# Reordering of small Vector-engine steps in the two layer norms and the hidden quantisation, with their waits

A Trainium2 kernel in raw Bass, reviewed for correctness before it was run.

## The reference

~~~python
import numpy as np
import jax
import jax.numpy as jnp
def _softmax(x, axis=-1):
    return jax.nn.softmax(x, axis=axis)
def _gelu(x):
    return jax.nn.gelu(x, approximate=True)
def _silu(x):
    return jax.nn.silu(x)
def _sigmoid(x):
    return jax.nn.sigmoid(x)
def _layernorm(x, axis=-1, eps=1e-05):
    m = jnp.mean(x, axis=axis, keepdims=True)
    v = jnp.var(x, axis=axis, keepdims=True)
    return (x - m) / jnp.sqrt(v + eps)
def _scatter_add(tgt, idx, src, axis=0):
    return tgt.at[idx].add(src)
def _segment_sum(src, seg, n):
    return jax.ops.segment_sum(src, seg, n)
kernel_name = 'mk_xattn_ffn_d1_seqx_r8_e0f634'
def setup_inputs(seed: int=0):
    np.random.seed(seed)
    _w = jnp.asarray
    def _rec_inputs():
        import jax
        import jax.numpy as jnp
        _rk = jax.random.key(seed)
        x = -0.0002928 + 1 * jax.random.normal(jax.random.fold_in(_rk, 1), (128, 64, 128), jnp.float32)
        _lenS = 64 - jax.random.randint(jax.random.fold_in(_rk, 7), (128,), 0, max(1, 64 // 4) + 1, jnp.int32)
        _lenS2 = 64 - jax.random.randint(jax.random.fold_in(_rk, 8), (128,), 0, max(1, 64 // 4) + 1, jnp.int32)
        _ctx_1024P = jax.random.normal(jax.random.fold_in(_rk, 11), (128, 16, 128), jnp.float32)
        _ctx_1024c = jax.random.dirichlet(jax.random.fold_in(_rk, 511), 0.3 * jnp.ones((16,), jnp.float32), (128, 64))
        _ctx_1024t = jnp.einsum('bsk,bkd->bsd', _ctx_1024c, _ctx_1024P)
        _ctx_1024t = _ctx_1024t * jax.lax.rsqrt(jnp.mean(jnp.square(_ctx_1024t)) + 1e-12) * 0.953939
        ctx_1024 = -1.39393e-06 + 0.999914 * (_ctx_1024t + 0.3 * jax.random.normal(jax.random.fold_in(_rk, 611), (128, 64, 128), jnp.float32))
        _validS = jnp.arange(64)[None, :] < _lenS[:, None]
        _validS2 = jnp.arange(64)[None, :] < _lenS2[:, None]
        _causal = jnp.tril(jnp.ones((64, 64), dtype=bool))
        mask_BxS2_bf0 = jnp.logical_not(jnp.ones((128, 64), dtype=bool))
        return (x, ctx_1024, mask_BxS2_bf0)
    x, ctx_1024, mask_BxS2_bf0 = _rec_inputs()
    def _L0_xattn_setup():
        import jax, jax.numpy as jnp
        import numpy as np
        DIM = 128
        HEADS = 16
        DIM_HEAD = 64
        INNER = HEADS * DIM_HEAD
        B, N = (2, 256)
        SCALE = DIM_HEAD ** (-0.5)
        key = jax.random.key(seed)
        ks = jax.random.split(key, 9)
        s_in = 1.0 / np.sqrt(DIM)
        s_inner = 1.0 / np.sqrt(INNER)
        return {'q': jax.random.normal(ks[0], (B, N, DIM), jnp.float32), 'k': jax.random.normal(ks[1], (B, N, DIM), jnp.float32), 'v': jax.random.normal(ks[2], (B, N, DIM), jnp.float32), 'Wq': jax.random.normal(ks[3], (DIM, INNER), jnp.float32) * s_in, 'Wk': jax.random.normal(ks[4], (DIM, INNER), jnp.float32) * s_in, 'Wv': jax.random.normal(ks[5], (DIM, INNER), jnp.float32) * s_in, 'Wo': jax.random.normal(ks[6], (INNER, DIM), jnp.float32) * s_inner, 'bo': jax.random.normal(ks[7], (DIM,), jnp.float32) * s_inner, 'mask': jnp.zeros((B, N), dtype=bool)}
    _L0_xattn_all = _L0_xattn_setup()
    _L0_xattn_in = {k: v for k, v in _L0_xattn_all.items() if k in ('Wq', 'Wk', 'Wv', 'Wo', 'bo')}
    del _L0_xattn_all
    def _L0_ffn_setup():
        import jax, jax.numpy as jnp
        import numpy as np
        HIDDEN = 128
        INNER = 512
        def _weight_quant(w):
            scale = 1.0 / jnp.clip(jnp.mean(jnp.abs(w)), 1e-05)
            wq = jnp.clip(jnp.round(w * scale), -1.0, 1.0) / scale
            return w + jax.lax.stop_gradient(wq - w)
        def _act_quant(x):
            scale = 127.0 / jnp.clip(jnp.max(jnp.abs(x), axis=-1, keepdims=True), 1e-05)
            xq = jnp.clip(jnp.round(x * scale), -128.0, 127.0) / scale
            return x + jax.lax.stop_gradient(xq - x)
        def _bitlinear(x, w):
            return jnp.einsum('bsi,oi->bso', _act_quant(x), _weight_quant(w))
        key = jax.random.key(seed)
        k0, k1, k2, k3 = jax.random.split(key, 4)
        x = jax.random.normal(k0, (4, 256, HIDDEN), dtype=jnp.float32)
        w_gate = jax.random.normal(k1, (INNER, HIDDEN), dtype=jnp.float32) / np.sqrt(HIDDEN)
        w_up = jax.random.normal(k2, (INNER, HIDDEN), dtype=jnp.float32) / np.sqrt(HIDDEN)
        w_down = jax.random.normal(k3, (HIDDEN, INNER), dtype=jnp.float32) / np.sqrt(INNER)
        return {'x': x, 'w_gate': w_gate, 'w_up': w_up, 'w_down': w_down}
    _L0_ffn_all = _L0_ffn_setup()
    _L0_ffn_in = {k: v for k, v in _L0_ffn_all.items() if k in ('w_gate', 'w_up', 'w_down')}
    del _L0_ffn_all
    return {'x': x, 'ctx_1024': ctx_1024, 'mask_BxS2_bf0': mask_BxS2_bf0, 'L0_xattn_Wq': _L0_xattn_in['Wq'], 'L0_xattn_Wk': _L0_xattn_in['Wk'], 'L0_xattn_Wv': _L0_xattn_in['Wv'], 'L0_xattn_Wo': _L0_xattn_in['Wo'], 'L0_xattn_bo': _L0_xattn_in['bo'], 'L0_ffn_w_gate': _L0_ffn_in['w_gate'], 'L0_ffn_w_up': _L0_ffn_in['w_up'], 'L0_ffn_w_down': _L0_ffn_in['w_down']}
def reference(x, ctx_1024, mask_BxS2_bf0, L0_xattn_Wq, L0_xattn_Wk, L0_xattn_Wv, L0_xattn_Wo, L0_xattn_bo, L0_ffn_w_gate, L0_ffn_w_up, L0_ffn_w_down):
    import jax
    import jax.numpy as jnp
    def _L0_xattn_ref(q, k, v, Wq, Wk, Wv, Wo, bo, mask):
        import jax, jax.numpy as jnp
        import numpy as np
        DIM = 128
        HEADS = 16
        DIM_HEAD = 64
        INNER = HEADS * DIM_HEAD
        B, N = (2, 256)
        SCALE = DIM_HEAD ** (-0.5)
        b, n, _ = q.shape
        h, d = (HEADS, DIM_HEAD)
        def split_heads(x):
            return x.reshape(b, n, h, d).transpose(0, 2, 1, 3)
        qh = split_heads(q @ Wq)
        kh = split_heads(k @ Wk)
        vh = split_heads(v @ Wv)
        dots = jnp.einsum('bhid,bhjd->bhij', qh, kh) * SCALE
        mask_value = -jnp.finfo(dots.dtype).max
        dots = jnp.where(mask[:, None, None, :], mask_value, dots)
        causal = jnp.triu(jnp.ones((n, n), dtype=bool), k=1)
        dots = jnp.where(causal[None, None, :, :], mask_value, dots)
        attn = jax.nn.softmax(dots, axis=-1)
        out = jnp.einsum('bhij,bhjd->bhid', attn, vh)
        out = out.transpose(0, 2, 1, 3).reshape(b, n, h * d)
        return out @ Wo + bo
    def _L0_ffn_ref(x, w_gate, w_up, w_down):
        import jax, jax.numpy as jnp
        import numpy as np
        HIDDEN = 128
        INNER = 512
        def _weight_quant(w):
            scale = 1.0 / jnp.clip(jnp.mean(jnp.abs(w)), 1e-05)
            wq = jnp.clip(jnp.round(w * scale), -1.0, 1.0) / scale
            return w + jax.lax.stop_gradient(wq - w)
        def _act_quant(x):
            scale = 127.0 / jnp.clip(jnp.max(jnp.abs(x), axis=-1, keepdims=True), 1e-05)
            xq = jnp.clip(jnp.round(x * scale), -128.0, 127.0) / scale
            return x + jax.lax.stop_gradient(xq - x)
        def _bitlinear(x, w):
            return jnp.einsum('bsi,oi->bso', _act_quant(x), _weight_quant(w))
        gate = jax.nn.silu(_bitlinear(x, w_gate))
        up = _bitlinear(x, w_up)
        return _bitlinear(gate * up, w_down)
    x = x + _L0_xattn_ref(_layernorm(x, axis=-1), ctx_1024, ctx_1024, L0_xattn_Wq, L0_xattn_Wk, L0_xattn_Wv, L0_xattn_Wo, L0_xattn_bo, mask_BxS2_bf0)
    x = x + _L0_ffn_ref(_layernorm(x, axis=-1), L0_ffn_w_gate, L0_ffn_w_up, L0_ffn_w_down)
    return x
_drawn_inputs = setup_inputs
def setup_inputs(seed=0):
    import zlib
    import numpy as np
    out = dict(_drawn_inputs(seed))
    spreads = {}
    factors = {}
    for name, (base, spread) in spreads.items():
        noise = np.random.default_rng([zlib.crc32(name.encode()), seed]).standard_normal(out[name].shape)
        drawn = base * np.exp(spread * noise) if base else spread * noise
        out[name] = jnp.asarray(drawn.astype(out[name].dtype))
    for name, factor in factors.items():
        out[name] = (out[name] * factor).astype(out[name].dtype)
    return out
~~~

## The kernel before

This version passed the check below.

~~~python
import math
from contextlib import ExitStack
import numpy as np
import concourse.bass as bass
from concourse import mybir
F32 = mybir.dt.float32
F32R = mybir.dt.float32r
BF16 = mybir.dt.bfloat16
U8 = mybir.dt.uint8
ALU = mybir.AluOpType
ACT = mybir.ActivationFunctionType
AX = mybir.AxisListType.X
P = 128
FLT_MAX = float(np.finfo(np.float32).max)
ROUND = 1.5 * 2.0**23
EPS_LN = 1e-5
EPS_Q = 1e-5
QMAX = 127.0
def build(nc, x, ctx, mask, wq, wk, wv, wo, bo, w_gate, w_up, w_down, ident, causal, chooser, out):
    B, S, D = x.shape
    INNER = wq.shape[1]
    DH = 64
    H = INNER // DH
    HP = H // 2
    F = w_gate.shape[0]
    FB = F // P
    PAIRS = B * S // P
    GP = 4
    GROUPS = PAIRS // GP
    BODY = 2 * GP
    BODIES = PAIRS // BODY
    BANK = 512
    SCALE = DH ** -0.5
    assert D == P and 2 * S == P and H == 16 and PAIRS % BODY == 0 and F == BANK
    tok = lambda a: a.rearrange("b s d -> (b s) d").rearrange("(g q p) d -> g p q d", q=GP, p=P)
    x_g, ctx_g, out_g = tok(x), tok(ctx), tok(out)
    with ExitStack() as es:
        sb = lambda name, shape, dt=F32: es.enter_context(nc.sbuf_tensor(name, shape, dt))
        sem = lambda name: es.enter_context(nc.semaphore(name))
        ps = lambda name, n: es.enter_context(nc.psum_tensor(name, [P, n * BANK], F32))
        ps_s = ps("ps_s", 2)
        ps_kv = ps("ps_kv", 2)
        ps_a = ps("ps_a", 1)
        ps_b = ps("ps_b", 1)
        ps_g = ps("ps_g", 1)
        ps_u = ps("ps_u", 1)
        id_sb = sb("id_sb", [P, P])
        causal_sb = sb("causal_sb", [P, S])
        bo_sb = sb("bo_sb", [P, D])
        m_hi = sb("m_hi", [P, 2, HP, D], F32R)
        m_lo = sb("m_lo", [P, 2, HP, D], F32R)
        n_sb = sb("n_sb", [P, 2, HP, D])
        wg_t = sb("wg_t", [P, F], BF16)
        wu_t = sb("wu_t", [P, F], BF16)
        wd_t = sb("wd_t", [P, FB, D], BF16)
        ws = sb("ws", [P, 3])
        ws_rec = sb("ws_rec", [P, 3])
        ws_half = sb("ws_half", [P, 1])
        neg_half = sb("neg_half", [P, 1])
        neg_round = sb("neg_round", [P, 1])
        bias_sb = sb("bias_sb", [P, PAIRS, S])
        ctx_in = [sb(f"ctx_in{i}", [P, GP, D]) for i in range(2)]
        x_in = [sb(f"x_in{i}", [P, GP, D]) for i in range(2)]
        x_res = [sb(f"x_res{i}", [P, GP, D]) for i in range(2)]
        xn = [sb(f"xn{i}", [P, GP, D]) for i in range(2)]
        ctx_t = [sb(f"ctx_t{i}", [P, GP * P]) for i in range(2)]
        xn_t = [sb(f"xn_t{i}", [P, GP * P]) for i in range(2)]
        ct_hi = sb("ct_hi", [P, GP * P], F32R)
        ct_lo = sb("ct_lo", [P, GP * P], F32R)
        kp = [sb(f"kp{i}", [P, H, GP * P]) for i in range(2)]
        x1 = [sb(f"x1_{i}", [P, GP, D]) for i in range(2)]
        vp = [sb(f"vp{i}", [P, 2, HP, D]) for i in range(2)]
        prob = [sb(f"prob{i}", [P, H, S]) for i in range(2)]
        prob_t = sb("prob_t", [P, HP, P])
        row_max = [sb(f"row_max{i}", [P, H]) for i in range(2)]
        row_sum = sb("row_sum", [P, H])
        row_rec = [sb(f"row_rec{i}", [P, H]) for i in range(2)]
        st1, mv1, ve1, rs1 = sb("st1", [P, 6]), sb("mv1", [P, 2]), sb("ve1", [P, 1]), sb("rs1", [P, 1])
        st2, mv2, ve2, rs2 = sb("st2", [P, 6]), sb("mv2", [P, 2]), sb("ve2", [P, 1]), sb("rs2", [P, 1])
        xn2 = sb("xn2", [P, D])
        xq = sb("xq", [P, D])
        xq_t = sb("xq_t", [P, P], BF16)
        amax2, clip2, qs2 = sb("amax2", [P, 1]), sb("clip2", [P, 1]), sb("qs2", [P, 1])
        g_half = sb("g_half", [P, 4])
        h_scale = sb("h_scale", [P, 4])
        o_scale = sb("o_scale", [P, 4])
        tanh_sb = sb("tanh_sb", [P, F])
        gated = sb("gated", [P, F])
        hid = sb("hid", [P, F])
        hid_q = sb("hid_q", [P, F])
        hid_t = sb("hid_t", [P, FB, P], BF16)
        amax3, clip3, rec3, qs3 = (sb(n, [P, 1]) for n in ("amax3", "clip3", "rec3", "qs3"))
        scratch = kp[1][:, :, :].rearrange("p a b -> p (a b)")
        cut = lambda i, n=1024: scratch[:, i * 1024:i * 1024 + n]
        w_raw = [cut(0), cut(1), cut(2)]
        w_t = [cut(3 + i).rearrange("p (a d) -> p a d", d=D) for i in range(3)]
        wo_sb = cut(6).rearrange("p (a d) -> p a d", d=D)
        f_raw = kp[0][:, :, :].rearrange("p a b -> p (a b)")[:, 0:3 * F].rearrange("p (w f) -> p w f", w=3)
        tern = [hid, hid_q, gated]
        ones_sb = xn2
        f_sum = row_sum
        mask_u8 = sb("mask_u8", [2, PAIRS * S], U8)
        mask_bf = sb("mask_bf", [2, PAIRS * S], BF16)
        choose_f = sb("choose_f", [2, P])
        choose = sb("choose", [2, P], BF16)
        wqkv_in, wo_in, ffn_in, id_in, mask_in, small_in = (sem(n) for n in (
            "wqkv_in", "wo_in", "ffn_in", "id_in", "mask_in", "small_in"))
        ctx_loaded = [sem(f"ctx_loaded{i}") for i in range(2)]
        x_loaded = [sem(f"x_loaded{i}") for i in range(2)]
        xres_loaded = [sem(f"xres_loaded{i}") for i in range(2)]
        stored = [sem(f"stored{i}") for i in range(2)]
        const_set, absum_done, mean_ready, mean_done, tern_step = (sem(n) for n in (
            "const_set", "absum_done", "mean_ready", "mean_done", "tern_step"))
        wt_ready, wt_act, wt_dve, tern_t, tern_evac = (sem(n) for n in (
            "wt_ready", "wt_act", "wt_dve", "tern_t", "tern_evac"))
        m_ready, m_hi_done, m_lo_done, n_ready, n_done = (sem(n) for n in (
            "m_ready", "m_hi_done", "m_lo_done", "n_ready", "n_done"))
        mask_step, maskrow_ready, bias_done = sem("mask_step"), sem("maskrow_ready"), sem("bias_done")
        ctxt_ready, xnt_ready, k_ready, v_ready, scores_ready = (sem(n) for n in (
            "ctxt_ready", "xnt_ready", "k_ready", "v_ready", "scores_ready"))
        pt_ready, attn_ready, xqt_ready, gate_ready, up_ready, ht_ready, down_ready = (sem(n) for n in (
            "pt_ready", "attn_ready", "xqt_ready", "gate_ready", "up_ready", "ht_ready", "down_ready"))
        ctxt_evac, xnt_evac, k_evac, v_evac, pt_evac, xqt_evac, ht_evac, exp_done, tanh_done = (sem(n) for n in (
            "ctxt_evac", "xnt_evac", "k_evac", "v_evac", "pt_evac", "xqt_evac", "ht_evac", "exp_done", "tanh_done"))
        ctlo_ready, biased, max_done, sum_step, ln1_step, xn_ready = (sem(n) for n in (
            "ctlo_ready", "biased", "max_done", "sum_step", "ln1_step", "xn_ready"))
        x1_done, ln2_step, xq_ready, h_step, hq_ready, x2_done = (sem(n) for n in (
            "x1_done", "ln2_step", "xq_ready", "h_step", "hq_ready", "x2_done"))
        shifted, normed, rstd1_done, rstd2_done, xres_ready = (sem(n) for n in (
            "shifted", "normed", "rstd1_done", "rstd2_done", "xres_ready"))
        LN1_STEPS, LN2_STEPS, H_STEPS = 3, 9, 7
        def live(it, c, back=0):
            return not isinstance(it, int) or 0 <= BODY * it + c - back < PAIRS
        def group_ahead(it, c, n):
            return not isinstance(it, int) or 2 * it + c // GP + n < GROUPS
        def slots(eng, slot, tail):
            for c in range(BODY):
                slot(0, c)
            with eng.Fori(1, BODIES - 1) as it:
                for c in range(BODY):
                    slot(it, c)
            for c in range(BODY + tail):
                slot(BODIES - 1, c)
        block = es.enter_context(nc.Block())
        @block.sync
        def _(sp):
            sp.dma_start(id_sb[:], ident).then_inc(id_in, 16)
            for w, dst in zip((wq, wk, wv), w_raw):
                sp.dma_start(dst, w).then_inc(wqkv_in, 16)
            for w, t in enumerate((w_gate, w_up)):
                sp.dma_start(f_raw[:, w, :].rearrange("p (a d) -> p a d", d=D),
                             t.rearrange("(a p) d -> p a d", p=P)).then_inc(ffn_in, 16)
            sp.dma_start(f_raw[:, 2, :], w_down).then_inc(ffn_in, 16)
            sp.dma_start(wo_sb, wo.rearrange("(a p) e -> p a e", p=P)).then_inc(wo_in, 16)
            for g in range(2):
                sp.dma_start(x_in[g][:], x_g[g]).then_inc(x_loaded[g], 16)
                sp.dma_start(ctx_in[g][:], ctx_g[g]).then_inc(ctx_loaded[g], 16)
            sp.dma_start(mask_u8[:, :].rearrange("b (p j) -> b p j", j=S),
                         mask.rearrange("(p b) j -> b p j", b=2)).then_inc(mask_in, 16)
            sp.dma_start(causal_sb[:], causal).then_inc(small_in, 16)
            sp.dma_start(choose_f[:], chooser).then_inc(small_in, 16)
            sp.dma_start(bo_sb[:], bo.rearrange("(o d) -> o d", o=1).broadcast_to([P, D])).then_inc(small_in, 16)
            sp.dma_start(x_res[0][:], x_g[0]).then_inc(xres_loaded[0], 16)
            def group(it, par):
                g = 2 * it + par
                dyn = lambda v, k: v[g + k] if isinstance(it, int) else v[bass.ds(g + k, 1)].rearrange(
                    "o p q d -> (o p) q d")
                if group_ahead(it, par * GP, 2):
                    sp.wait_ge(xn_ready, GP * g + GP)
                    sp.dma_start(x_in[par][:], dyn(x_g, 2)).then_inc(x_loaded[par], 16)
                    sp.wait_ge(ctxt_ready, g + 1)
                    sp.dma_start(ctx_in[par][:], dyn(ctx_g, 2)).then_inc(ctx_loaded[par], 16)
                if group_ahead(it, par * GP, 1):
                    if not isinstance(it, int) or g:
                        sp.wait_ge(x1_done, GP * g)
                    sp.dma_start(x_res[1 - par][:], dyn(x_g, 1)).then_inc(xres_loaded[1 - par], 16)
                if not isinstance(it, int) or g:
                    sp.wait_ge(x2_done, GP * g)
                    sp.dma_start(dyn(out_g, -1), x1[1 - par][:]).then_inc(stored[1 - par], 16)
            for par in range(2):
                group(0, par)
            with sp.Fori(1, BODIES - 1) as it:
                for par in range(2):
                    group(it, par)
            for par in range(2):
                group(BODIES - 1, par)
            sp.wait_ge(x2_done, PAIRS)
            sp.dma_start(out_g[GROUPS - 1], x1[1][:]).then_inc(stored[1], 16)
            for i in range(2):
                sp.wait_ge(stored[i], 16 * BODIES)
        @block.tensor
        def _(pe):
            mm = nc.tensor.matmul
            banks = [ps_s[:, 0:BANK], ps_s[:, BANK:], ps_kv[:, 0:BANK], ps_kv[:, BANK:],
                     ps_a[:, :], ps_b[:, :], ps_g[:, :], ps_u[:, :]]
            pe.wait_ge(id_in, 16)
            pe.wait_ge(wqkv_in, 48)
            for w in range(3):
                for half in range(2):
                    for k in range(4):
                        a = 4 * half + k
                        t = nc.tensor.transpose(banks[2 * w + half][:, k * P:(k + 1) * P],
                                                w_raw[w][:, a * P:(a + 1) * P], id_sb[:])
                    t.then_inc(wt_ready, 1)
            pe.wait_ge(absum_done, 3)
            pe.wait_ge(const_set, 3)
            mm(ps_g[:, 0:3], ones_sb[:], f_sum[:, 0:3], start=True, stop=True).then_inc(mean_ready, 1)
            for w in range(3):
                pe.wait_ge(tern_step, 3 * w + 3)
                if w == 0:
                    pe.wait_ge(mean_done, 1)
                if w == 2:
                    pe.wait_ge(tern_evac, 1)
                dst = (ps_g, ps_u, ps_g)[w]
                for k in range(4):
                    t = nc.tensor.transpose(dst[:, k * P:(k + 1) * P], tern[w][:, k * P:(k + 1) * P], id_sb[:])
                t.then_inc(tern_t, 1)
            pe.wait_ge(wt_act, 3)
            pe.wait_ge(wt_dve, 3)
            for par in range(2):
                r = slice(DH * par, DH * par + DH)
                for half in range(2):
                    for k in range(4):
                        a = 4 * half + k
                        t = mm(banks[2 * par + half][:, k * P:(k + 1) * P], w_t[1][r, a, :], w_t[0][r, a, :],
                               start=True, stop=True)
                    t.then_inc(m_ready, 1)
            pe.wait_ge(wo_in, 16)
            pe.wait_ge(tern_evac, 3)
            for par in range(2):
                r = slice(DH * par, DH * par + DH)
                for half in range(2):
                    for k in range(4):
                        a = 4 * half + k
                        t = mm(banks[4 + 2 * par + half][:, k * P:(k + 1) * P], w_t[2][r, a, :], wo_sb[r, a, :],
                               start=True, stop=True)
                    t.then_inc(n_ready, 1)
            pe.wait_ge(mask_step, 2)
            for k in range(8):
                if k < 4:
                    pe.wait_ge(m_lo_done, k + 1)
                else:
                    pe.wait_ge(n_done, k - 3)
                mm(banks[k], choose[:], mask_bf[:, k * BANK:(k + 1) * BANK],
                   start=True, stop=True).then_inc(maskrow_ready, 1)
            def transpose_group(par, first):
                for src, dst, done in ((ctx_in, ps_b, ctxt_ready), (xn, ps_a, xnt_ready)):
                    if src is xn:
                        pe.wait_ge(xn_ready, first[0])
                        if first[1] is not None:
                            pe.wait_ge(x1_done, first[1])
                    for k in range(GP):
                        t = nc.tensor.transpose(dst[:, k * P:(k + 1) * P], src[par][:, k, :], id_sb[:])
                    t.then_inc(done, 1)
            def k_unit(h, bank):
                dst = ps_kv[:, bank * BANK:(bank + 1) * BANK]
                hi, lo = m_hi[:, h % 2, h // 2, :], m_lo[:, h % 2, h // 2, :]
                mm(dst, hi, ct_hi[:], start=True, stop=False)
                mm(dst, hi, ct_lo[:], start=False, stop=False)
                mm(dst, lo, ct_hi[:], start=False, stop=True).then_inc(k_ready, 1)
            pe.wait_ge(bias_done, 8)
            pe.wait_ge(ctx_loaded[0], 16)
            transpose_group(0, (GP, None))
            pe.wait_ge(ctxt_evac, 2)
            pe.wait_ge(ctlo_ready, 1)
            for h in range(H):
                if h >= 2:
                    pe.wait_ge(k_evac, h - 1)
                k_unit(h, h % 2)
            def slot(it, c):
                s = BODY * it + c
                g, q, par = 2 * it + c // GP, c % GP, c // GP % 2
                if live(it, c) and q == 0 and group_ahead(it, c, 1):
                    pe.wait_ge(ctx_loaded[1 - par], 16 * (it + par + 1))
                    if live(it, c, 3):
                        pe.wait_ge(ht_evac, s - 2)
                    transpose_group(1 - par, (GP * g + 2 * GP, s - 1 if live(it, c, 2) else None))
                if live(it, c):
                    if q == 0:
                        pe.wait_ge(k_evac, 16 * g + 16)
                        pe.wait_ge(xnt_evac, g + 1)
                    if live(it, c, 1):
                        pe.wait_ge(biased, s)
                    for half in range(2):
                        for b in range(2):
                            cols = slice(q * P + b * S, q * P + b * S + S)
                            t = mm(ps_s[b * S:(b + 1) * S, half * BANK:(half + 1) * BANK], xn_t[par][:, cols],
                                   kp[par][:, half * 8:half * 8 + 8, cols], start=True, stop=True)
                    t.then_inc(scores_ready, 1)
                if live(it, c, 3):
                    pe.wait_ge(ht_evac, s - 2)
                    for k in range(FB):
                        t = mm(ps_g[:, 0:D], hid_t[:, k, :], wd_t[:, k, :], start=(k == 0), stop=(k == FB - 1))
                    t.then_inc(down_ready, 1)
                if live(it, c, 2):
                    if q == 0 and live(it, c) and group_ahead(it, c, 1):
                        pe.wait_ge(ctxt_evac, 2 * g + 4)
                    pe.wait_ge(xq_ready, s - 1)
                    nc.tensor.transpose(ps_b[:, 0:P], xq[:], id_sb[:]).then_inc(xqt_ready, 1)
                if live(it, c, 1):
                    pe.wait_ge(normed, s)
                    if q == 0 and live(it, c) and group_ahead(it, c, 1):
                        pe.wait_ge(xnt_evac, g + 2)
                    if live(it, c, 2):
                        pe.wait_ge(x1_done, s - 1)
                    for half, dst in enumerate((ps_a, ps_b)):
                        if half and live(it, c, 2):
                            pe.wait_ge(xqt_evac, s - 1)
                        for k in range(4):
                            a = 4 * half + k
                            t = nc.tensor.transpose(
                                dst[:, k * P:(k + 1) * P],
                                prob[(c - 1) % 2][:, 2 * a:2 * a + 2, :].rearrange("p h j -> p (h j)"), id_sb[:])
                        t.then_inc(pt_ready, 1)
                if live(it, c):
                    for u in range(4):
                        b, half = u // 2, u % 2
                        if u >= 2:
                            pe.wait_ge(v_evac, 4 * s + u - 1)
                        elif isinstance(it, int) and s > PAIRS - GP:
                            pe.wait_ge(v_evac, 4 * s + u - 1)
                        else:
                            pe.wait_ge(k_evac, 16 + 4 * s + u - 1)
                        for h2 in range(2):
                            t = mm(ps_kv[h2 * S:(h2 + 1) * S, (u % 2) * BANK:(u % 2 + 1) * BANK],
                                   ctx_t[par][:, q * P + b * S:q * P + b * S + S],
                                   n_sb[:, h2, 4 * half:4 * half + 4, :].rearrange("p a e -> p (a e)"),
                                   start=True, stop=True)
                        t.then_inc(v_ready, 1)
                if live(it, c, 2):
                    pe.wait_ge(xqt_evac, s - 1)
                    if live(it, c, 3):
                        pe.wait_ge(x2_done, s - 2)
                    mm(ps_g[:, :], xq_t[:], wg_t[:], start=True, stop=True).then_inc(gate_ready, 1)
                    mm(ps_u[:, :], xq_t[:], wu_t[:], start=True, stop=True).then_inc(up_ready, 1)
                if live(it, c, 1):
                    pe.wait_ge(pt_evac, 2 * s)
                    pe.wait_ge(v_evac, 4 * s)
                    for a in range(HP):
                        for b in range(2):
                            t = mm(ps_a[b * S:(b + 1) * S, 0:D], prob_t[:, a, b * S:(b + 1) * S],
                                   vp[(c - 1) % 2][:, b, a, :], start=(a == 0), stop=(a == HP - 1))
                    t.then_inc(attn_ready, 1)
                if live(it, c) and group_ahead(it, c, 1):
                    if q == 0:
                        pe.wait_ge(ctlo_ready, g + 2)
                    for u in range(4):
                        if u < 2:
                            pe.wait_ge(v_evac, 4 * s + 3 + u)
                        else:
                            pe.wait_ge(k_evac, 16 + 4 * s + u - 1)
                        k_unit(4 * q + u, u % 2)
                if live(it, c, 2):
                    pe.wait_ge(hq_ready, s - 1)
                    for k in range(FB):
                        t = nc.tensor.transpose(ps_b[:, k * P:(k + 1) * P], hid_q[:, k * P:(k + 1) * P], id_sb[:])
                    t.then_inc(ht_ready, 1)
            slots(pe, slot, 4 - 1)
        @block.scalar
        def _(act):
            copy = lambda dst, src, **kw: nc.scalar.activation(dst, src, ACT.Copy, **kw)
            banks = [ps_s[:, 0:BANK], ps_s[:, BANK:], ps_kv[:, 0:BANK], ps_kv[:, BANK:],
                     ps_a[:, :], ps_b[:, :], ps_g[:, :], ps_u[:, :]]
            flat = lambda t: t.rearrange("p a d -> p (a d)")
            for w in range(3):
                act.wait_ge(wt_ready, 2 * w + 1)
                copy(flat(w_t[w][:, 0:4, :]), banks[2 * w]).then_inc(wt_act, 1)
            for w, dst in enumerate((wg_t[:, :], wu_t[:, :], flat(wd_t[:, :, :]))):
                act.wait_ge(tern_t, w + 1)
                copy(dst, (ps_g, ps_u, ps_g)[w][:, :]).then_inc(tern_evac, 1)
            for k in range(4):
                act.wait_ge(m_ready, k + 1)
                copy(flat(m_hi[:, k // 2, 4 * (k % 2):4 * (k % 2) + 4, :]), banks[k], scale=SCALE).then_inc(m_hi_done, 1)
            for k in range(4):
                act.wait_ge(n_ready, k + 1)
                copy(flat(n_sb[:, k // 2, 4 * (k % 2):4 * (k % 2) + 4, :]), banks[4 + k]).then_inc(n_done, 1)
            def take_group(par, g):
                act.wait_ge(ctxt_ready, g + 1)
                copy(ctx_t[par][:], ps_b[:, :]).then_inc(ctxt_evac, 1)
                copy(ct_hi[:], ps_b[:, :]).then_inc(ctxt_evac, 1)
                act.wait_ge(xnt_ready, g + 1)
                copy(xn_t[par][:], ps_a[:, :]).then_inc(xnt_evac, 1)
            def take_k(par, h, n, bank):
                act.wait_ge(k_ready, n)
                copy(kp[par][:, h, :], ps_kv[:, bank * BANK:(bank + 1) * BANK]).then_inc(k_evac, 1)
            take_group(0, 0)
            for h in range(H):
                take_k(0, h, h + 1, h % 2)
            def slot(it, c):
                s = BODY * it + c
                g, q, par = 2 * it + c // GP, c % GP, c // GP % 2
                if live(it, c) and q == 0 and group_ahead(it, c, 1):
                    take_group(1 - par, g + 1)
                if live(it, c, 2):
                    act.wait_ge(xqt_ready, s - 1)
                    nc.scalar.activation(xq_t[:], ps_b[:, 0:P], ACT.Identity, bias=neg_round[:]).then_inc(xqt_evac, 1)
                if live(it, c, 1):
                    for half, src in enumerate((ps_a, ps_b)):
                        act.wait_ge(pt_ready, 2 * s - 1 + half)
                        copy(flat(prob_t[:, 4 * half:4 * half + 4, :]), src[:, :]).then_inc(pt_evac, 1)
                if live(it, c):
                    for u in range(4):
                        b, half = u // 2, u % 2
                        act.wait_ge(v_ready, 4 * s + u + 1)
                        copy(flat(vp[c % 2][:, b, 4 * half:4 * half + 4, :]),
                             ps_kv[:, (u % 2) * BANK:(u % 2 + 1) * BANK]).then_inc(v_evac, 1)
                    act.wait_ge(shifted, s + 1)
                    nc.scalar.activation(prob[c % 2][:], prob[c % 2][:], ACT.Exp).then_inc(exp_done, 1)
                if live(it, c, 2):
                    act.wait_ge(gate_ready, s - 1)
                    act.wait_ge(ln2_step, LN2_STEPS * (s - 1))
                    nc.scalar.activation(tanh_sb[:], ps_g[:, :], ACT.Tanh,
                                         scale=g_half[:, (c - 2) % 4:(c - 2) % 4 + 1]).then_inc(tanh_done, 1)
                if live(it, c) and group_ahead(it, c, 1):
                    for u in range(4):
                        take_k(1 - par, 4 * q + u, 16 + 4 * s + u + 1, u % 2)
                if live(it, c, 2):
                    act.wait_ge(ht_ready, s - 1)
                    nc.scalar.activation(flat(hid_t[:, :, :]), ps_b[:, :], ACT.Identity,
                                         bias=neg_round[:]).then_inc(ht_evac, 1)
            slots(act, slot, 3)
        @block.vector
        def _(dve):
            v = nc.vector
            v.memset(ones_sb[:], 1.0).then_inc(const_set, 1)
            v.memset(neg_half[:], -0.5).then_inc(const_set, 1)
            v.memset(neg_round[:], -ROUND).then_inc(const_set, 1)
            dve.wait_ge(ffn_in, 48)
            for w in range(3):
                v.tensor_reduce(f_sum[:, w:w + 1], f_raw[:, w, :], AX, ALU.add,
                                apply_absolute_value=True).then_inc(absum_done, 1)
            banks = [ps_s[:, 0:BANK], ps_s[:, BANK:], ps_kv[:, 0:BANK], ps_kv[:, BANK:],
                     ps_a[:, :], ps_b[:, :], ps_g[:, :], ps_u[:, :]]
            flat = lambda t: t.rearrange("p a d -> p (a d)")
            for w in range(3):
                dve.wait_ge(wt_ready, 2 * w + 2)
                v.tensor_copy(flat(w_t[w][:, 4:8, :]), banks[2 * w + 1]).then_inc(wt_dve, 1)
            dve.wait_ge(mean_ready, 1)
            v.tensor_scalar(ws[:], ps_g[:, 0:3], 1.0 / (F * D), EPS_Q, ALU.mult, ALU.max).then_inc(mean_done, 1)
            dve.wait_ge(mean_done, 1)
            v.reciprocal(ws_rec[:], ws[:]).then_inc(mean_done, 1)
            v.tensor_scalar(ws_half[:], ws[:, 0:1], 0.5, None, ALU.mult).then_inc(mean_done, 1)
            dve.wait_ge(mean_done, 3)
            for w in range(3):
                v.tensor_scalar(tern[w][:], f_raw[:, w, :], ws_rec[:, w:w + 1], ROUND,
                                ALU.mult, ALU.add).then_inc(tern_step, 1)
                dve.wait_ge(tern_step, 3 * w + 1)
                v.tensor_scalar(tern[w][:], tern[w][:], ROUND, 1.0, ALU.subtract, ALU.min).then_inc(tern_step, 1)
                dve.wait_ge(tern_step, 3 * w + 2)
                v.tensor_scalar(tern[w][:], tern[w][:], -1.0, None, ALU.max).then_inc(tern_step, 1)
            dve.wait_ge(mask_in, 16)
            dve.wait_ge(small_in, 48)
            v.tensor_copy(mask_bf[:], mask_u8[:]).then_inc(mask_step, 1)
            v.tensor_copy(choose[:], choose_f[:]).then_inc(mask_step, 1)
            for k in range(4):
                dve.wait_ge(m_hi_done, k + 1)
                v.scalar_tensor_tensor(flat(m_lo[:, k // 2, 4 * (k % 2):4 * (k % 2) + 4, :]), banks[k], SCALE,
                                       flat(m_hi[:, k // 2, 4 * (k % 2):4 * (k % 2) + 4, :]).bitcast(F32),
                                       ALU.mult, ALU.subtract).then_inc(m_lo_done, 1)
            def ln1_stats(par, q, t, first):
                if first is not None:
                    dve.wait_ge(x_loaded[par], first)
                v.bn_stats(st1[:], x_in[par][:, q, :]).then_inc(ln1_step, 1)
                dve.wait_ge(ln1_step, LN1_STEPS * t + 1)
                dve.wait_ge(const_set, 3)
                v.bn_aggr(mv1[:], st1[:]).then_inc(ln1_step, 1)
                dve.wait_ge(ln1_step, LN1_STEPS * t + 2)
                v.tensor_scalar(ve1[:], mv1[:, 1:2], EPS_LN, None, ALU.add).then_inc(ln1_step, 1)
            def ln1_apply(par, q, t):
                dve.wait_ge(rstd1_done, t + 1)
                v.tensor_scalar(xn[par][:, q, :], x_in[par][:, q, :], mv1[:, 0:1], rs1[:],
                                ALU.subtract, ALU.mult).then_inc(xn_ready, 1)
            def split_ctx(par, g):
                dve.wait_ge(ctxt_evac, 2 * g + 2)
                v.tensor_tensor(ct_lo[:], ctx_t[par][:], ct_hi[:].bitcast(F32), ALU.subtract).then_inc(ctlo_ready, 1)
            for t in range(GP):
                ln1_stats(0, t, t, 16 if t == 0 else None)
                ln1_apply(0, t, t)
            for k in range(8):
                dve.wait_ge(maskrow_ready, k + 1)
                n = BANK // S
                v.scalar_tensor_tensor(bias_sb[:, k * n:(k + 1) * n, :],
                                       banks[k].rearrange("p (n j) -> p n j", j=S), -FLT_MAX,
                                       causal_sb[:].rearrange("p (o j) -> p o j", o=1).broadcast_to([P, n, S]),
                                       ALU.mult, ALU.min).then_inc(bias_done, 1)
            split_ctx(0, 0)
            for t in range(GP, 2 * GP):
                ln1_stats(1, t - GP, t, 16 if t == GP else None)
                ln1_apply(1, t - GP, t)
            def slot(it, c):
                s = BODY * it + c
                g, q, par = 2 * it + c // GP, c % GP, c // GP % 2
                if live(it, c):
                    dve.wait_ge(scores_ready, s + 1)
                    pair_bias = bias_sb[:, s:s + 1, :] if isinstance(it, int) else bias_sb[:, bass.ds(s, 1), :]
                    v.tensor_tensor(prob[c % 2][:], ps_s[:, :].rearrange("p (h j) -> p h j", j=S),
                                    pair_bias.broadcast_to([P, H, S]), ALU.add).then_inc(biased, 1)
                    dve.wait_ge(biased, s + 1)
                    v.tensor_reduce(row_max[c % 2][:], prob[c % 2][:], AX, ALU.max).then_inc(max_done, 1)
                if live(it, c, 3):
                    dve.wait_ge(down_ready, s - 2)
                    d = (c - 3) % BODY
                    o = x1[d // GP][:, d % GP, :]
                    v.scalar_tensor_tensor(o, ps_g[:, 0:D], o_scale[:, d % 4:d % 4 + 1], o,
                                           ALU.mult, ALU.add).then_inc(x2_done, 1)
                if live(it, c) and q == 0 and group_ahead(it, c, 1):
                    split_ctx(1 - par, g + 1)
                if live(it, c) and group_ahead(it, c, 2):
                    ln1_stats(par, q, s + BODY, 16 * (it + 2) if q == 0 else None)
                if live(it, c):
                    dve.wait_ge(exp_done, s + 1)
                    v.tensor_reduce(row_sum[:], prob[c % 2][:], AX, ALU.add).then_inc(sum_step, 1)
                    dve.wait_ge(sum_step, 2 * s + 1)
                    v.reciprocal(row_rec[c % 2][:], row_sum[:]).then_inc(sum_step, 1)
                if live(it, c) and group_ahead(it, c, 2):
                    ln1_apply(par, q, s + BODY)
                if live(it, c, 2):
                    k = (c - 2) % 4
                    n = H_STEPS * (s - 2)
                    dve.wait_ge(tanh_done, s - 1)
                    v.scalar_tensor_tensor(gated[:], tanh_sb[:], 1.0, ps_g[:, :], ALU.add, ALU.mult).then_inc(h_step, 1)
                    dve.wait_ge(h_step, n + 1)
                    dve.wait_ge(up_ready, s - 1)
                    v.tensor_tensor(hid[:], gated[:], ps_u[:, :], ALU.mult).then_inc(h_step, 1)
                    dve.wait_ge(h_step, n + 2)
                    v.tensor_reduce(amax3[:], hid[:], AX, ALU.max, apply_absolute_value=True).then_inc(h_step, 1)
                    dve.wait_ge(h_step, n + 3)
                    v.tensor_scalar(clip3[:], amax3[:], h_scale[:, k:k + 1], EPS_Q, ALU.mult, ALU.max).then_inc(h_step, 1)
                    dve.wait_ge(h_step, n + 4)
                    v.reciprocal(rec3[:], clip3[:]).then_inc(h_step, 1)
                    v.tensor_scalar(o_scale[:, k:k + 1], clip3[:], ws[:, 2:3], 1.0 / QMAX,
                                    ALU.mult, ALU.mult).then_inc(h_step, 1)
                    dve.wait_ge(h_step, n + 5)
                    v.tensor_scalar(qs3[:], rec3[:], h_scale[:, k:k + 1], QMAX, ALU.mult, ALU.mult).then_inc(h_step, 1)
                    dve.wait_ge(h_step, n + 7)
                    v.tensor_scalar(hid_q[:], hid[:], qs3[:], ROUND, ALU.mult, ALU.add).then_inc(hq_ready, 1)
                if live(it, c, 1):
                    d = (c - 1) % BODY
                    k = d % 4
                    n = LN2_STEPS * (s - 1)
                    x1_d = x1[d // GP][:, k, :]
                    if k == 0:
                        if isinstance(it, int):
                            gd = (s - 1) // GP
                            dve.wait_ge(xres_ready, gd + 1)
                            if gd >= 2:
                                dve.wait_ge(stored[gd % 2], 16 * (gd // 2))
                        else:
                            dve.wait_ge(xres_ready, 2 * it + d // GP + 1)
                            dve.wait_ge(stored[d // GP], 16 * it)
                    dve.wait_ge(attn_ready, s)
                    v.tensor_tensor(x1_d, ps_a[:, 0:D], x_res[d // GP][:, k, :], ALU.add).then_inc(x1_done, 1)
                    dve.wait_ge(x1_done, s)
                    v.bn_stats(st2[:], x1_d).then_inc(ln2_step, 1)
                    dve.wait_ge(ln2_step, n + 1)
                    dve.wait_ge(const_set, 3)
                    v.bn_aggr(mv2[:], st2[:]).then_inc(ln2_step, 1)
                    dve.wait_ge(ln2_step, n + 2)
                    v.tensor_scalar(ve2[:], mv2[:, 1:2], EPS_LN, None, ALU.add).then_inc(ln2_step, 1)
                    dve.wait_ge(rstd2_done, s)
                    v.tensor_scalar(xn2[:], x1_d, mv2[:, 0:1], rs2[:], ALU.subtract, ALU.mult).then_inc(ln2_step, 1)
                    dve.wait_ge(ln2_step, n + 4)
                    v.tensor_reduce(amax2[:], xn2[:], AX, ALU.max, apply_absolute_value=True).then_inc(ln2_step, 1)
                    dve.wait_ge(ln2_step, n + 5)
                    v.tensor_scalar(clip2[:], amax2[:], EPS_Q, 1.0 / QMAX, ALU.max, ALU.mult).then_inc(ln2_step, 1)
                    dve.wait_ge(ln2_step, n + 6)
                    v.reciprocal(qs2[:], clip2[:]).then_inc(ln2_step, 1)
                    v.tensor_scalar(g_half[:, k:k + 1], clip2[:], ws_half[:], None, ALU.mult).then_inc(ln2_step, 1)
                    dve.wait_ge(ln2_step, n + 7)
                    if live(it, c, 2):
                        dve.wait_ge(xqt_ready, s - 1)
                    v.tensor_scalar(xq[:], xn2[:], qs2[:], ROUND, ALU.mult, ALU.add).then_inc(xq_ready, 1)
                    dve.wait_ge(ln2_step, n + 8)
                    v.tensor_scalar(h_scale[:, k:k + 1], g_half[:, k:k + 1], clip2[:], ws[:, 1:2],
                                    ALU.mult, ALU.mult).then_inc(ln2_step, 1)
            slots(dve, slot, 3)
        @block.gpsimd
        def _(pool):
            p = nc.gpsimd
            def rstd(dst, src, done):
                p.tensor_tensor(dst[:], src[:], neg_half[:], ALU.pow).then_inc(done, 1)
            def residual(par, g, loaded):
                pool.wait_ge(xres_loaded[par], loaded)
                p.tensor_tensor(x_res[par][:], x_res[par][:],
                                bo_sb[:].rearrange("p (o d) -> p o d", o=1).broadcast_to([P, GP, D]),
                                ALU.add).then_inc(xres_ready, 1)
            pool.wait_ge(const_set, 3)
            for t in range(2 * GP):
                pool.wait_ge(ln1_step, LN1_STEPS * (t + 1))
                rstd(rs1, ve1, rstd1_done)
            pool.wait_ge(small_in, 48)
            def slot(it, c):
                s = BODY * it + c
                q, par = c % GP, c // GP % 2
                rows = lambda t: t[:].rearrange("p (h o) -> p h o", o=1).broadcast_to([P, H, S])
                if live(it, c) and q == 0:
                    residual(par, 2 * it + par, 16 * (it + 1))
                if live(it, c):
                    pool.wait_ge(max_done, s + 1)
                    p.tensor_tensor(prob[c % 2][:], prob[c % 2][:], rows(row_max[c % 2]),
                                    ALU.subtract).then_inc(shifted, 1)
                if live(it, c) and group_ahead(it, c, 2):
                    pool.wait_ge(ln1_step, LN1_STEPS * (s + BODY + 1))
                    rstd(rs1, ve1, rstd1_done)
                if live(it, c):
                    pool.wait_ge(sum_step, 2 * s + 2)
                    p.tensor_tensor(prob[c % 2][:], prob[c % 2][:], rows(row_rec[c % 2]),
                                    ALU.mult).then_inc(normed, 1)
                if live(it, c, 1):
                    pool.wait_ge(ln2_step, LN2_STEPS * (s - 1) + 3)
                    rstd(rs2, ve2, rstd2_done)
            slots(pool, slot, 3)
_INS = ["x", "ctx_1024", "mask_BxS2_bf0", "L0_xattn_Wq", "L0_xattn_Wk", "L0_xattn_Wv", "L0_xattn_Wo",
        "L0_xattn_bo", "L0_ffn_w_gate", "L0_ffn_w_up", "L0_ffn_w_down"]
def kernel(**inputs):
    import concourse.bacc as bacc
    from concourse.bass_utils import run_bass_kernel_spmd
    nc = bacc.Bacc("TRN2", target_bir_lowering=False, num_devices=1)
    arrays, args = {}, []
    for name in _INS:
        a = np.ascontiguousarray(inputs[name])
        arrays[f"in_{name}"] = a.view(np.uint8) if a.dtype == np.bool_ else a
    S = inputs["x"].shape[1]
    i, j = np.arange(P)[:, None] % S, np.arange(S)[None, :]
    arrays["c_ident"] = np.eye(P, dtype=np.float32)
    arrays["c_causal"] = np.where(j > i, -FLT_MAX, 0.0).astype(np.float32)
    arrays["c_chooser"] = (np.arange(P)[None, :] // S == np.arange(2)[:, None]).astype(np.float32)
    for name, a in arrays.items():
        args.append(nc.dram_tensor(name, a.shape, mybir.dt.from_np(a.dtype), kind="ExternalInput").ap())
    out = nc.dram_tensor("out", inputs["x"].shape, F32, kind="ExternalOutput").ap()
    build(nc, *args, out)
    r = run_bass_kernel_spmd(nc, [arrays], core_ids=[0])
    return r.results[0]["out"]
~~~

## The change

The change takes the standing `const_set` waits out of both layer-norm chains and puts useful Vector-engine work between `bn_stats` and `bn_aggr`. In the steady loop, the first norm's aggregation now follows the softmax row sum, so the two dependent chains fill each other's gaps. The `o_scale` product, which is only needed one slot later, leaves the hidden-quantisation chain and runs inside the second norm. The path to `hid_q` becomes one instruction shorter, and the step counts per trip stay the same.

~~~diff
--- before.py
+++ after.py
@@ -460,10 +460,9 @@
             def ln1_stats(par, q, t, first):
                 if first is not None:
                     dve.wait_ge(x_loaded[par], first)
                 v.bn_stats(st1[:], x_in[par][:, q, :]).then_inc(ln1_step, 1)
-                dve.wait_ge(ln1_step, LN1_STEPS * t + 1)
-                dve.wait_ge(const_set, 3)
+            def ln1_aggregate(t):
                 v.bn_aggr(mv1[:], st1[:]).then_inc(ln1_step, 1)
                 dve.wait_ge(ln1_step, LN1_STEPS * t + 2)
                 v.tensor_scalar(ve1[:], mv1[:, 1:2], EPS_LN, None, ALU.add).then_inc(ln1_step, 1)
             def ln1_apply(par, q, t):
@@ -474,8 +473,10 @@
                 dve.wait_ge(ctxt_evac, 2 * g + 2)
                 v.tensor_tensor(ct_lo[:], ctx_t[par][:], ct_hi[:].bitcast(F32), ALU.subtract).then_inc(ctlo_ready, 1)
             for t in range(GP):
                 ln1_stats(0, t, t, 16 if t == 0 else None)
+                dve.wait_ge(ln1_step, LN1_STEPS * t + 1)
+                ln1_aggregate(t)
                 ln1_apply(0, t, t)
             for k in range(8):
                 dve.wait_ge(maskrow_ready, k + 1)
                 n = BANK // S
@@ -485,8 +486,10 @@
                                        ALU.mult, ALU.min).then_inc(bias_done, 1)
             split_ctx(0, 0)
             for t in range(GP, 2 * GP):
                 ln1_stats(1, t - GP, t, 16 if t == GP else None)
+                dve.wait_ge(ln1_step, LN1_STEPS * t + 1)
+                ln1_aggregate(t)
                 ln1_apply(1, t - GP, t)
             def slot(it, c):
                 s = BODY * it + c
                 g, q, par = 2 * it + c // GP, c % GP, c // GP % 2
@@ -506,11 +509,14 @@
                 if live(it, c) and q == 0 and group_ahead(it, c, 1):
                     split_ctx(1 - par, g + 1)
                 if live(it, c) and group_ahead(it, c, 2):
                     ln1_stats(par, q, s + BODY, 16 * (it + 2) if q == 0 else None)
+                    dve.wait_ge(ln1_step, LN1_STEPS * (s + BODY) + 1)
                 if live(it, c):
                     dve.wait_ge(exp_done, s + 1)
                     v.tensor_reduce(row_sum[:], prob[c % 2][:], AX, ALU.add).then_inc(sum_step, 1)
+                    if group_ahead(it, c, 2):
+                        ln1_aggregate(s + BODY)
                     dve.wait_ge(sum_step, 2 * s + 1)
                     v.reciprocal(row_rec[c % 2][:], row_sum[:]).then_inc(sum_step, 1)
                 if live(it, c) and group_ahead(it, c, 2):
                     ln1_apply(par, q, s + BODY)
@@ -527,13 +533,11 @@
                     dve.wait_ge(h_step, n + 3)
                     v.tensor_scalar(clip3[:], amax3[:], h_scale[:, k:k + 1], EPS_Q, ALU.mult, ALU.max).then_inc(h_step, 1)
                     dve.wait_ge(h_step, n + 4)
                     v.reciprocal(rec3[:], clip3[:]).then_inc(h_step, 1)
-                    v.tensor_scalar(o_scale[:, k:k + 1], clip3[:], ws[:, 2:3], 1.0 / QMAX,
-                                    ALU.mult, ALU.mult).then_inc(h_step, 1)
                     dve.wait_ge(h_step, n + 5)
                     v.tensor_scalar(qs3[:], rec3[:], h_scale[:, k:k + 1], QMAX, ALU.mult, ALU.mult).then_inc(h_step, 1)
-                    dve.wait_ge(h_step, n + 7)
+                    dve.wait_ge(h_step, n + 6)
                     v.tensor_scalar(hid_q[:], hid[:], qs3[:], ROUND, ALU.mult, ALU.add).then_inc(hq_ready, 1)
                 if live(it, c, 1):
                     d = (c - 1) % BODY
                     k = d % 4
@@ -552,9 +556,13 @@
                     v.tensor_tensor(x1_d, ps_a[:, 0:D], x_res[d // GP][:, k, :], ALU.add).then_inc(x1_done, 1)
                     dve.wait_ge(x1_done, s)
                     v.bn_stats(st2[:], x1_d).then_inc(ln2_step, 1)
                     dve.wait_ge(ln2_step, n + 1)
-                    dve.wait_ge(const_set, 3)
+                if live(it, c, 2):
+                    k2 = (c - 2) % 4
+                    v.tensor_scalar(o_scale[:, k2:k2 + 1], clip3[:], ws[:, 2:3], 1.0 / QMAX,
+                                    ALU.mult, ALU.mult).then_inc(h_step, 1)
+                if live(it, c, 1):
                     v.bn_aggr(mv2[:], st2[:]).then_inc(ln2_step, 1)
                     dve.wait_ge(ln2_step, n + 2)
                     v.tensor_scalar(ve2[:], mv2[:, 1:2], EPS_LN, None, ALU.add).then_inc(ln2_step, 1)
                     dve.wait_ge(rstd2_done, s)
~~~

## The check

The check is the build for the chip, then a run in the instruction-level simulator with its race detector on. The run must end, and the outputs must be finite and agree with the reference within bounds. The ways it can end:

A. it passes
B. a data race: two accesses to the same memory (SBUF, PSUM or DRAM) that nothing orders, a PSUM bank conflict among them
C. a semaphore race: a wait that different increments can meet, or an increment or clear that is not ordered with a wait and can change what the wait sees
D. deadlock or hang: instructions wait on each other for ever, whether the build finds the cycle, the simulator stops, or the run times out
E. NaN or inf turns up in an output or on the way
F. wrong values: finite, but they differ from the reference by more than the check allows
G. a read of memory that was never written or still holds another tile's data, or an access out of bounds
H. the build refuses the kernel: no space, an operand or instruction that the hardware rules do not allow, or a check of the builder such as low-precision accumulation
I. the chip stops the program with an error

## The review, before the run

**Counts on `h_step`.** The old order was gated, hid, amax3, clip3, rec3, o_scale, qs3. The new order puts qs3 at n+6 and `o_scale` at n+7. `dve.wait_ge(h_step, n + 6)` before `hid_q` therefore covers qs3. There are still seven increments per pair, so the next trip's n+1 includes the moved one. All increments come from one engine in program order, so no wait is ambiguous.

**Counts on `ln1_step` and `ln2_step`.** They remain three and nine per pair. Both prologue loops call stats, wait, aggregate, apply. In the slot, stats and aggregation run under the same condition, `live(it, c)` with `group_ahead(it, c, 2)`.

**st1, mv1, ve1.** `bn_aggr` still follows a wait for its `bn_stats`, and `ve1` follows the wait for +2. The old `mv1` reader precedes the new `bn_stats`, whose completion is awaited. The earlier `ve1` reader is covered by `rstd1_done`. Safe.

**Deadlock.** Pool runs the subtraction, then rstd1, then the normalising multiply. DVE now aggregates after `exp_done`, which of these three steps in the slot needs only the subtraction. It posts `ve1` before waiting for `rstd1_done`. No cycle.

**Removed `const_set` waits.** Pool and PE still wait for 3. ACT's use of `neg_round` is ordered through PE and `xqt_ready`. Safe.

**clip3.** `o_scale` reads it after the waits through n+6. The next write comes after h_step 7(s-1)+3, which includes the moved read. Safe.

**o_scale, write to read.** This deserves the least trust. Pair p is written in slot p+2 and read in slot p+3 by `v.scalar_tensor_tensor(o, ps_g[:, 0:D], o_scale[:, d % 4:d % 4 + 1], ...)`. Both instructions are on DVE. The Trainium skill's VectorE page says that program order and the pipeline drain do not make a same-engine read-after-write safe, and names a per-partition scalar operand as a stale case. The old kernel waited for n+7 before `hid_q`, which also covered `o_scale`. That wait is gone, and no wait names h_step n+7 before the read.

In slots 2 to 64 there is an indirect order. `bn_aggr` follows `o_scale` on the same queue, and `dve.wait_ge(ln2_step, n + 2)` waits for it. In-order completion then covers the earlier write.

The tail has no such cover. PAIRS is 64 and the last body runs s = 56 to 66:
- Slot 65 (c = 9): `live(it, c, 2)` holds for pair 63. `live(it, c, 1)` asks for pair 64 and is false. The `o_scale` write to column 3 is DVE's last instruction in the slot, with no `bn_aggr` and no ln2 wait after it.
- Slot 66 (c = 10): only `live(it, c, 3)` holds. DVE waits for `down_ready` 64 and reads `o_scale` column 3.

`down_ready` 64 comes from PE after `ht_evac`, `ht_ready` and `hq_ready` 64. The last is raised by `hid_q`, which precedes `o_scale` in the DVE stream. The chain therefore says nothing about the completion of `o_scale`. The write and read are neighbouring DVE instructions with no ordering edge.

In simulated time the write should finish long before the matmul chain returns, so values would probably be right. A detector working from semaphore order must still report the pair. Every other same-engine read-after-write here has a direct or transitive wait, such as `dve.wait_ge(biased, s + 1)` before the max, which suggests the detector demands one.

**Numerics, shapes, columns.** The arithmetic is unchanged. `k2 = (c - 2) % 4` matches the read's `d % 4`. No PSUM access moves into a conflicting window.

The remaining doubt is whether the detector treats same-engine accesses as ordered by program order.

A 0.17, B 0.77, C 0.02, D 0.01, E 0.005, F 0.01, G 0.005, H 0.005, I 0.005.

Forecast: B.

## The result

The version failed with a data race.

~~~text
RaceCondition: Single-core race (core 0)
READ(o_scale) without proper synchronization with prior op WRITE(o_scale) which is DVE instruction #1842, but this READ is only synchronized with DVE instructions through #1841.
Prior Instruction I-5265 : DVE TensorScalarPtr out=[dt.float32@o_scale_set+3:[[4, 128], [1, 1]]] in=[dt.float32@clip3_set:[[1, 128], [1, 1]], dt.float32@ws_set+2:[[3, 128], [1, 1]], 0.007874015748031496] op0=AluOpType.mult reverse0=False op1=AluOpType.mult reverse1=False apply_transpose=False is_tensor_scalar_addr=False is_scalar_tensor_tensor=False is_tensor_tensor_scan=False negate_second_output=False  update:S[h_step]++1
Current Instruction I-5267 : DVE TensorScalarPtr wait:S[down_ready]>=64 out=[dt.float32@x1_1_set+384:[[512, 128], [1, 128]]] in=[dt.float32@ps_g_set:[[512, 128], [1, 128]], dt.float32@o_scale_set+3:[[4, 128], [1, 1]], dt.float32@x1_1_set+384:[[512, 128], [1, 128]]] op0=AluOpType.mult reverse0=False op1=AluOpType.add reverse1=False apply_transpose=False is_tensor_scalar_addr=False is_scalar_tensor_tensor=True is_tensor_tensor_scan=False negate_second_output=False  update:S[x2_done]++1
~~~

## The repair

A later version passed the same check. Against the failing version:

~~~diff
--- before.py
+++ after.py
@@ -501,6 +501,7 @@
                     dve.wait_ge(biased, s + 1)
                     v.tensor_reduce(row_max[c % 2][:], prob[c % 2][:], AX, ALU.max).then_inc(max_done, 1)
                 if live(it, c, 3):
+                    dve.wait_ge(h_step, H_STEPS * (s - 2))
                     dve.wait_ge(down_ready, s - 2)
                     d = (c - 3) % BODY
                     o = x1[d // GP][:, d % GP, :]
~~~

## Why

**The fault.** The change moved the `o_scale` product from before `hid_q` to a later place in the slot and relied on what happens to follow it there. Before, `dve.wait_ge(h_step, n + 7)` stood ahead of `hid_q` and included `o_scale`. So `hq_ready`, and everything derived from it, implied that `o_scale` had completed. Now the wait is `n + 6`, `o_scale` is the seventh step, and no wait on `h_step` stands between it and its reader one slot later.

**Why it mostly holds.** In slot s the `o_scale` of pair s-2 is followed on DVE by the `bn_aggr` of pair s-1. `dve.wait_ge(ln2_step, n + 2)` waits for that later instruction, which covers the one before it. This needs `live(it, c, 1)`. With 64 pairs it is true in slots 1 to 64 and false in slot 65.

**The message, counted out.** The last body has s = 56 + c.

- Slot 65 (c = 9) handles pair 63 under `live(it, c, 2)`. DVE issues `hid_q`, which raises `hq_ready` to 64, and then `o_scale` column 3. The `live(it, c, 1)` part is dead, so nothing follows.
- In the same slot PE waits for `hq_ready` 64, transposes and raises `ht_ready` to 64. ACT then raises `ht_evac` to 64.
- In slot 66 (c = 10) PE waits for `ht_evac` 64, runs the down matmuls and raises `down_ready` to 64. DVE waits for that and reads `o_scale` column 3 into `x1[1]`, row 3.

This matches the printed text: the current instruction has `wait:S[down_ready]>=64`, reads `o_scale_set+3` and writes `x1_1_set+384`, which is 3 × 128. The chain covers the DVE stream through `hid_q` and not the `o_scale` write after it. By code order `hid_q` is the DVE instruction just before `o_scale`. That accounts for "only synchronized with DVE instructions through #1841" when the write is #1842.

**The repair.** One line, `dve.wait_ge(h_step, H_STEPS * (s - 2))`, is added ahead of the read. At s = 66 it asks for 7 × 64 = 448, the total of all `h_step` increments, the last of which is made by that `o_scale`. In any slot s the value equals the seven steps of each of the pairs 0 to s-3, all issued earlier in the same DVE stream. The wait therefore names the exact producer and cannot block for ever.

It is a cure and does not merely quieten the checker, because the read now waits for the completion of the write itself. In slots 3 to 65 it repeats an order that `ln2_step` already gave. Only slot 66 needs it.

Every other line of the change stayed as it was in the version that passed. The moved first-norm `bn_aggr` and the dropped `const_set` waits have no part in this failure. The `n + 6` before `hid_q` is the right count for `qs3`, but with it `hq_ready` no longer implies that `o_scale` has completed.

**Not settled.** The check stopped at the race, so the evidence does not show whether the failing version's values would have been right. The gain in time from the reordering is not shown either.

## On a chip

Harm on a chip is possible in principle but unlikely here, and it was not run. The Trainium skill's VectorE page reports that a `[P,1]` statistic from `tensor_reduce` used as the scalar operand of the very next DVE instruction is read stale when no semaphore lies between them; this pair is close to that shape, with no wait on the write itself. By the code, however, the reader is held until `down_ready` 64, which follows transposes on PE, an activation and four matmuls after `hid_q`, so the short `o_scale` write would almost surely have landed by luck of timing.

## The review in hindsight

The review was right, in letter and in place. The deciding step was to run the slot function into its tail. It first found the indirect order through `bn_aggr` and `dve.wait_ge(ln2_step, n + 2)`, then asked in which slot that cover is absent: "`live(it, c, 2)` holds for pair 63. `live(it, c, 1)` asks for pair 64 and is false." It then followed `down_ready` 64 back to `hid_q` and saw that `hid_q` precedes `o_scale`. The reported numbers #1841 and #1842 agree with that.

It left one doubt open, whether the detector accepts program order on one engine. The message settles it: both accesses are on DVE and the pair is reported. The code already leaned that way, as the review noted with `dve.wait_ge(biased, s + 1)`.

## What to carry to other kernels

When an instruction moves past a wait that used to cover it, find every reader of its result and name the wait that now implies its completion, even when writer and reader share an engine. If the cover comes from a neighbouring instruction, check that the neighbour is issued under the same condition. In a software pipeline, walk the drain slots one by one, since stages fall away there and take their waits with them. A wait on the producer's own counter at the reader does not lean on another stage being live, but check that its count can be met only once that producer has completed.
